# Rework of how the per-row factor vector `q_row` is exponentiated on the Scalar engine, with the waits around it

A Trainium2 kernel in raw Bass, reviewed for correctness before it was run.

## The reference

~~~python
import numpy as np
import jax
import jax.numpy as jnp
def _softmax(x, axis=-1):
    return jax.nn.softmax(x, axis=axis)
def _gelu(x):
    return jax.nn.gelu(x, approximate=True)
def _silu(x):
    return jax.nn.silu(x)
def _sigmoid(x):
    return jax.nn.sigmoid(x)
def _layernorm(x, axis=-1, eps=1e-05):
    m = jnp.mean(x, axis=axis, keepdims=True)
    v = jnp.var(x, axis=axis, keepdims=True)
    return (x - m) / jnp.sqrt(v + eps)
def _scatter_add(tgt, idx, src, axis=0):
    return tgt.at[idx].add(src)
def _segment_sum(src, seg, n):
    return jax.ops.segment_sum(src, seg, n)
kernel_name = 'mk_adj_resnorm_d1_adj_r2_415a81'
def setup_inputs(seed: int=0):
    np.random.seed(seed)
    _w = jnp.asarray
    def _rec_inputs():
        import jax
        import jax.numpy as jnp
        _gk = jax.random.key(seed)
        x = 0.0002279 + 0.9999 * jax.random.normal(jax.random.fold_in(_gk, 1), (4096, 128), jnp.float32)
        _a = jax.random.bernoulli(jax.random.fold_in(_gk, 2), 0.00195312, (4096, 4096))
        _a = jnp.logical_or(_a, jnp.swapaxes(_a, -1, -2))
        _a = jnp.logical_or(_a, jnp.eye(4096, dtype=bool))
        adj = _a.astype(jnp.int32)
        return (x, adj)
    x, adj = _rec_inputs()
    def _L0_gnn_setup():
        import jax, jax.numpy as jnp
        import numpy as np
        N, D = (4096, 128)
        key = jax.random.key(seed)
        k1, k2, k3 = jax.random.split(key, 3)
        adj = jax.random.randint(k1, (N, N), 0, 2, dtype=jnp.int32)
        emb = jax.random.normal(k2, (N, D), dtype=jnp.float32)
        attn = jax.random.normal(k3, (2 * D, 1), dtype=jnp.float32)
        return {'adj': adj, 'emb': emb, 'attn': attn}
    _L0_gnn_all = _L0_gnn_setup()
    _L0_gnn_in = {k: v for k, v in _L0_gnn_all.items() if k in ('attn',)}
    del _L0_gnn_all
    return {'x': x, 'adj': adj, 'L0_gnn_attn': _L0_gnn_in['attn']}
def reference(x, adj, L0_gnn_attn):
    import jax
    import jax.numpy as jnp
    def _L0_gnn_ref(adj, emb, attn):
        import jax, jax.numpy as jnp
        import numpy as np
        N, D = (4096, 128)
        d = emb.shape[1]
        s_i = emb @ attn[:d]
        s_j = emb @ attn[d:]
        e = jax.nn.leaky_relu(s_i + s_j.T, negative_slope=0.2)
        neg_inf = jnp.float32(-1000000000.0)
        e = e + jnp.where(adj > 0, jnp.float32(0.0), neg_inf)
        alpha = jax.nn.softmax(e, axis=1)
        return alpha @ emb
    x = _layernorm(x + _L0_gnn_ref(adj, x, L0_gnn_attn), axis=-1)
    return x
_drawn_inputs = setup_inputs
def setup_inputs(seed=0):
    import zlib
    import numpy as np
    out = dict(_drawn_inputs(seed))
    spreads = {}
    factors = {}
    for name, (base, spread) in spreads.items():
        noise = np.random.default_rng([zlib.crc32(name.encode()), seed]).standard_normal(out[name].shape)
        drawn = base * np.exp(spread * noise) if base else spread * noise
        out[name] = jnp.asarray(drawn.astype(out[name].dtype))
    for name, factor in factors.items():
        out[name] = (out[name] * factor).astype(out[name].dtype)
    return out
~~~

## The kernel before

This version read memory that it had not written, or went out of bounds:

~~~text
RuntimeError: Attempt to read data for sbuf tensor q_row (id: 12) accessed memory that's partially uninitialized
~~~

~~~python
import concourse.bass as bass
from concourse import mybir
from contextlib import ExitStack
def gat_kernel(nc: bass.Bass, x: bass.AP, adj: bass.AP, attn: bass.AP, out: bass.AP):
    fp32 = mybir.dt.float32
    i32 = mybir.dt.int32
    u8 = mybir.dt.uint8
    u32 = mybir.dt.uint32
    ALU = mybir.AluOpType
    ACT = mybir.ActivationFunctionType
    X = mybir.AxisListType.X
    P = 128
    N, D = x.shape
    D1 = D + 1
    PITCH = D + 2
    Q = 4
    B = 32
    K = 4
    F = 2
    QC = F * B * K
    STRIPE = Q * QC
    STRIPES = N // STRIPE
    SC = F * K
    CHUNKS = STRIPES * SC
    TILES = N // P
    T = 8
    ROWS = T * P
    BLOCKS = N // ROWS
    H = 2
    UROWS = ROWS // H
    G = UROWS // B
    UNITS = STRIPES * H
    ADJ_SLOTS = 4
    BYTE_SLOTS = 4
    W_SLOTS = 8
    TURN_AT = [4, 7]
    HALVED = 2
    HC = HALVED * SC
    LAST = 5
    GROUP = 2
    SLOPE = 0.2
    EPS = 1e-5
    NEG_INF = -1e9
    LEAST = 1e-37
    MOST = 1e28
    BANK = 512
    RB = N // BANK
    S_J_COL = 2 * P
    S_I_BANK = [4, 5, 0, 1, 2, 3, 6, 7]
    adj_v = adj.rearrange("(u g a) (st q c) -> u st q a g c", g=G, a=B, q=Q, c=QC)
    xj_v = x.rearrange("(st q f b k) d -> q st b f (k d)", q=Q, f=F, b=B, k=K)
    xi_v = x.rearrange("(t p) d -> p t d", p=P)
    out_v = out.rearrange("(t p) d -> p t d", p=P)
    with ExitStack() as ctx:
        def sb(name, shape, dt):
            return ctx.enter_context(nc.sbuf_tensor(name, shape, dt))
        def sem(name):
            return ctx.enter_context(nc.semaphore(name))
        adj_in = sb("adj_in", [P, ADJ_SLOTS, G, QC], i32)
        mask_bytes = sb("mask_bytes", [P, BYTE_SLOTS, G, QC], u8)
        mask_t = sb("mask_t", [P, 2, F, ROWS, K], u8)
        weights = sb("weights", [P, W_SLOTS, ROWS], fp32)
        x_raw = sb("x_raw", [P, CHUNKS, D], fp32)
        xj = sb("xj", [P, CHUNKS, PITCH], fp32)
        q_row = sb("q_row", [P, N], fp32)
        prod = sb("prod", [P, CHUNKS, D], fp32)
        unused = sb("unused", [P, T, D], fp32)
        y = sb("y", [P, T, D], fp32)
        attn_i = sb("attn_i", [P, 1], fp32)
        attn_iw = sb("attn_iw", [P, P], fp32)
        attn_j = sb("attn_j", [P, D], fp32)
        ident = sb("ident", [P, P], fp32)
        ones = sb("ones", [P, P], fp32)
        s_j = sb("s_j", [P, CHUNKS], fp32)
        r_j = sb("r_j", [P, CHUNKS], fp32)
        d_j = sb("d_j", [P, CHUNKS], fp32)
        smax = sb("smax", [P, 2], fp32)
        shift = sb("shift", [P, 3], fp32)
        rden = sb("rden", [P, T], fp32)
        total = sb("total", [P, T], fp32)
        neg_mean = sb("neg_mean", [P, T], fp32)
        square_sum = sb("square_sum", [P, T], fp32)
        variance = sb("variance", [P, T], fp32)
        half = sb("half", [P, T], fp32)
        rstd = sb("rstd", [P, T], fp32)
        half_moments = sb("half_moments", [P, T, 6], fp32)
        moments = sb("moments", [P, T, 2], fp32)
        offset = sb("offset", [P, T], fp32)
        sig_bias = sb("sig_bias", [P, 1], fp32)
        worst = sb("worst", [P, T + 2], fp32)
        again = sb("again", [1, 1], i32)
        attn_col = sb("attn_col", [P, 1], fp32)
        attn_row = sb("attn_row", [P, D], fp32)
        s_i = sb("s_i", [P, TILES], fp32)
        neg_max = sb("neg_max", [P, 2], fp32)
        den = sb("den", [P, 2], fp32)
        deviation = sb("deviation", [P, 2], fp32)
        eps = sb("eps", [P, 1], fp32)
        xT_slot = W_SLOTS - N // ROWS
        xT = weights[:, xT_slot:, :].rearrange("p w i -> p (w i)")
        xi = prod
        rows = adj_in[:, :, :, :].rearrange("p s g c -> p s (g c)")
        adj_rows = rows[:, 0, :]
        scores = rows[:, 1, :].bitcast(fp32)
        leaky = rows[:, 2, :].bitcast(fp32)
        turned = rows[:, 3, :].bitcast(fp32)
        s_j_row = q_row
        banks = [ctx.enter_context(nc.psum_tensor(f"bank{i}", [P, BANK], fp32)) for i in range(8)]
        x_loaded = [sem(f"x_loaded{st}") for st in range(STRIPES)]
        attn_j_loaded = sem("attn_j_loaded")
        attn_loaded = sem("attn_loaded")
        first_half_loaded = sem("first_half_loaded")
        adj_loaded = [sem(f"adj_loaded{i}") for i in range(ADJ_SLOTS)]
        xi_loaded = sem("xi_loaded")
        y_free = sem("y_free")
        ident_zeroed = sem("ident_zeroed")
        consts_ready = sem("consts_ready")
        attn_wide = sem("attn_wide")
        xT_in_psum = sem("xT_in_psum")
        xT_ready = sem("xT_ready")
        s_i_in_psum = sem("s_i_in_psum")
        products_ready = sem("products_ready")
        s_j_ready = sem("s_j_ready")
        last_s_j_in_psum = sem("last_s_j_in_psum")
        first_bytes_ready = sem("first_bytes_ready")
        row_max_ready = sem("row_max_ready")
        max_turned = sem("max_turned")
        max_found = sem("max_found")
        max_spread = sem("max_spread")
        shift_ready = sem("shift_ready")
        factors_ready = sem("factors_ready")
        s_i_ready = sem("s_i_ready")
        q_ready = sem("q_ready")
        xj_scaled = sem("xj_scaled")
        bytes_ready = sem("bytes_ready")
        mask_ready = sem("mask_ready")
        weights_ready = sem("weights_ready")
        weights_used = sem("weights_used")
        tile_summed = sem("tile_summed")
        den_ready = sem("den_ready")
        rden_ready = sem("rden_ready")
        y_ready = sem("y_ready")
        total_ready = sem("total_ready")
        mean_ready = sem("mean_ready")
        squares_ready = sem("squares_ready")
        half_moments_ready = sem("half_moments_ready")
        moments_ready = sem("moments_ready")
        variance_ready = sem("variance_ready")
        rstd_ready = sem("rstd_ready")
        offset_ready = sem("offset_ready")
        out_ready = sem("out_ready")
        worst_ready = sem("worst_ready")
        worst_turned = sem("worst_turned")
        worst_found = sem("worst_found")
        again_ready = sem("again_ready")
        attn_again = sem("attn_again")
        wide_again = sem("wide_again")
        x_turned = sem("x_turned")
        x_turned_ready = sem("x_turned_ready")
        s_j_in_psum = sem("s_j_in_psum")
        s_j_row_ready = sem("s_j_row_ready")
        s_i_products = sem("s_i_products")
        adj_rows_free = sem("adj_rows_free")
        adj_rows_loaded = sem("adj_rows_loaded")
        score_step = sem("score_step")
        scores_ready = sem("scores_ready")
        probs_ready = sem("probs_ready")
        probs_turned = sem("probs_turned")
        turned_ready = sem("turned_ready")
        sum_ready = sem("sum_ready")
        row_step = sem("row_step")
        mean_again = sem("mean_again")
        squares_again = sem("squares_again")
        deviation_ready = sem("deviation_ready")
        scale_ready = sem("scale_ready")
        row_out_ready = sem("row_out_ready")
        row_stored = sem("row_stored")
        block = ctx.enter_context(nc.Block())
        @block.sync
        def _(sp):
            for st in range(STRIPES):
                for q in range(Q):
                    sp.dma_start(x_raw[B * q:B * (q + 1), st * SC:(st + 1) * SC, :].rearrange("b (f k) d -> b f (k d)", f=F),
                                 xj_v[q, st, :, :, :]).then_inc(x_loaded[st], 16)
                if st == 0:
                    sp.dma_start(attn_j[:], attn[D:2 * D, :].rearrange("d o -> o d").broadcast_to([P, D])
                                 ).then_inc(attn_j_loaded, 16)
                if st == 1:
                    sp.dma_start(attn_i[:], attn[0:D, :]).then_inc(attn_loaded, 16)
                    sp.dma_start(attn_col[:], attn[D:2 * D, :]).then_inc(attn_loaded, 16)
            def load_unit(ib, u):
                for q in range(Q):
                    sp.dma_start(adj_in[B * q:B * (q + 1), u % ADJ_SLOTS, :, :],
                                 adj_v[bass.ds(ib * H + u % H, 1), u // H, q, :, :, :].rearrange("o a g c -> (o a) g c")
                                 ).then_inc(adj_loaded[u % ADJ_SLOTS], 16)
            for g, loaded in ((slice(0, G // 2), first_half_loaded), (slice(G // 2, G), adj_loaded[0])):
                for q in range(Q):
                    sp.dma_start(adj_in[B * q:B * (q + 1), 0, g, :], adj_v[0, 0, q, :, g, :]).then_inc(loaded, 16)
            for u in range(1, ADJ_SLOTS):
                load_unit(0, u)
            for u in range(ADJ_SLOTS, UNITS):
                if u == ADJ_SLOTS:
                    sp.wait_ge(first_bytes_ready, 2)
                else:
                    sp.wait_ge(bytes_ready, u - ADJ_SLOTS)
                load_unit(0, u)
            sp.wait_ge(s_j_ready, STRIPES)
            sp.dma_start(xi[:, 0:T, :], xi_v[:, 0:T, :]).then_inc(y_free, 16)
            def load_block(ib):
                for u in range(UNITS):
                    sp.wait_ge(bytes_ready, ib * UNITS + (u - ADJ_SLOTS))
                    load_unit(ib, u)
            load_block(1)
            sp.dma_start(xi[:, T:, :], xi_v[:, T:, :]).then_inc(xi_loaded, 16)
            with sp.Fori(2, BLOCKS) as ib:
                load_block(ib)
            sp.wait_ge(again_ready, 1)
            with sp.If(sp.value_load(again[0:1, 0:1], min_val=0, max_val=1) > 0):
                sp.dma_start(attn_row[:], attn[0:D, :].rearrange("d o -> o d").broadcast_to([P, D])).then_inc(attn_again, 16)
                with sp.Fori(0, TILES) as t:
                    sp.wait_ge(adj_rows_free, t + 1)
                    sp.dma_start(adj_rows, adj[bass.ds(t * P, P), :]).then_inc(adj_rows_loaded, 16)
        @block.gpsimd
        def _(pool):
            nc.gpsimd.memset(ident[:], 0.0).then_inc(ident_zeroed, 1)
            nc.gpsimd.memset(ones[:], 1.0)
            nc.gpsimd.memset(half[:], -0.5)
            nc.gpsimd.memset(sig_bias[:], -100.0)
            nc.gpsimd.memset(eps[:], EPS)
            nc.gpsimd.memset(worst[:], 0.0).then_inc(worst_ready, 1)
            pool.wait_ge(ident_zeroed, 1)
            nc.gpsimd.affine_select(out=ident[:], in_=ident[:], compare_op=ALU.not_equal, fill=1.0, base=0,
                                    pattern=[[-1, P]], channel_multiplier=1).then_inc(consts_ready, 1)
            def statistics(call, t0, n):
                g = slice(t0, t0 + n)
                pool.wait_ge(total_ready, call + 1)
                nc.gpsimd.tensor_scalar(neg_mean[:, g], total[:, g], -1.0 / D, 0.0,
                                        ALU.mult, ALU.add).then_inc(mean_ready, 1)
                pool.wait_ge(squares_ready, call + 1)
                nc.gpsimd.tensor_scalar(variance[:, g], square_sum[:, g], 1.0 / D, EPS,
                                        ALU.mult, ALU.add).then_inc(variance_ready, 1)
                pool.wait_ge(variance_ready, call + 1)
                nc.gpsimd.tensor_tensor(rstd[:, g], variance[:, g], half[:, g], ALU.pow).then_inc(rstd_ready, 1)
                pool.wait_ge(rstd_ready, call + 1)
                nc.gpsimd.tensor_tensor(offset[:, g], neg_mean[:, g], rstd[:, g], ALU.mult).then_inc(offset_ready, 1)
            for ib in range(BLOCKS - 1):
                statistics(ib, 0, T)
            half_n = half[:, 0:GROUP]
            for g in range(T // GROUP):
                v = slice(g * GROUP, (g + 1) * GROUP)
                pool.wait_ge(moments_ready, (g + 1) * GROUP)
                nc.gpsimd.tensor_scalar(variance[:, v], moments[:, v, 1], 1.0, EPS,
                                        ALU.mult, ALU.add)
                nc.gpsimd.tensor_scalar(neg_mean[:, v], moments[:, v, 0], -1.0, 0.0,
                                        ALU.mult, ALU.add).then_inc(variance_ready, 1)
                pool.wait_ge(variance_ready, BLOCKS + g)
                nc.gpsimd.tensor_tensor(rstd[:, v], variance[:, v], half_n, ALU.pow).then_inc(rstd_ready, 1)
                pool.wait_ge(rstd_ready, BLOCKS + g)
                nc.gpsimd.tensor_tensor(offset[:, v], neg_mean[:, v], rstd[:, v], ALU.mult).then_inc(offset_ready, 1)
        @block.scalar
        def _(act):
            for m in range(CHUNKS // K):
                act.wait_ge(xT_in_psum, m + 1)
                nc.scalar.copy(xT[:, m * BANK:(m + 1) * BANK], banks[m % 4][:, :]).then_inc(xT_ready, 1)
            act.wait_ge(shift_ready, 1)
            nc.scalar.activation(d_j[:], s_j[:], ACT.Exp, bias=shift[:, 1:2], scale=SLOPE).then_inc(factors_ready, 1)
            nc.scalar.activation(r_j[:], s_j[:], ACT.Exp, bias=shift[:, 0:1], scale=1 - SLOPE)
            nc.scalar.activation(xj[:, :, D], s_j[:], ACT.Exp, bias=shift[:, 1:2], scale=SLOPE)
            q_row_v = q_row[:, :].rearrange("p (st q f b k) -> p st f k q b", q=Q, f=F, b=B, k=K)
            def s_i_piece(rb):
                act.wait_ge(s_i_in_psum, rb + 1)
                nc.scalar.activation(q_row_v[:, rb // F, rb % F, :, :, :],
                                     banks[S_I_BANK[rb]][:, :].rearrange("p (k q b) -> p k q b", k=K, q=Q),
                                     ACT.Relu, bias=shift[:, 2:3]).then_inc(s_i_ready, 1)
            def q_factors(first, last):
                act.wait_ge(s_i_ready, last // BANK)
                nc.scalar.activation(q_row[:, first:last], q_row[:, first:last], ACT.Exp,
                                     scale=SLOPE - 1).then_inc(q_ready, 1)
            for rb in range(ROWS // BANK):
                s_i_piece(rb)
                q_factors(rb * BANK, (rb + 1) * BANK)
            for rb in range(ROWS // BANK, RB):
                s_i_piece(rb)
            def to_bytes(ib, st, first=False):
                for h in range(H):
                    u = st * H + h
                    if first and u == 0:
                        continue
                    act.wait_ge(adj_loaded[u % ADJ_SLOTS], 16 * Q * (ib * (UNITS // ADJ_SLOTS) + u // ADJ_SLOTS + 1))
                    if not first:
                        act.wait_ge(mask_ready, ib * UNITS + (u - BYTE_SLOTS + 1))
                    nc.scalar.activation(mask_bytes[:, u % BYTE_SLOTS, :, :], adj_in[:, u % ADJ_SLOTS, :, :],
                                         ACT.Sigmoid, bias=sig_bias[:], scale=200.0).then_inc(bytes_ready, 1)
            def sum_rows(call, ib, t0, n):
                act.wait_ge(y_ready, ib * T + (t0 + n))
                for t in range(t0, t0 + n):
                    last = nc.scalar.activation(unused[:, t, :], y[:, t, :], ACT.Identity, accum_out=total[:, t:t + 1])
                last.then_inc(total_ready, 1)
            def sum_squares(call, t0, n):
                act.wait_ge(mean_ready, call + 1)
                for t in range(t0, t0 + n):
                    last = nc.scalar.activation(unused[:, t, :], y[:, t, :], ACT.Square, bias=neg_mean[:, t:t + 1],
                                                accum_out=square_sum[:, t:t + 1])
                last.then_inc(squares_ready, 1)
            def normalise(call, ib, t0, n):
                act.wait_ge(offset_ready, call + 1)
                for t in range(t0, t0 + n):
                    last = nc.scalar.activation(y[:, t, :], y[:, t, :], ACT.Identity, bias=offset[:, t:t + 1],
                                                scale=rstd[:, t:t + 1])
                last.then_inc(out_ready, 1)
                act.wait_ge(out_ready, call + 1)
                act.wait_ge(xi_loaded, 16)
                act.dma_start(out_v[:, bass.ds(ib * T + t0, n), :], y[:, t0:t0 + n, :]).then_inc(y_free, 16)
            to_bytes(0, 0, first=True)
            to_bytes(0, 1, first=True)
            to_bytes(0, 2)
            q_factors(ROWS, N)
            to_bytes(0, 3)
            with act.Fori(1, BLOCKS) as ib:
                to_bytes(ib, 0)
                to_bytes(ib, 1)
                sum_rows(ib - 1, ib - 1, 0, T)
                to_bytes(ib, 2)
                sum_squares(ib - 1, 0, T)
                to_bytes(ib, 3)
                normalise(ib - 1, ib - 1, 0, T)
            ib = BLOCKS - 1
            for g in range(T // GROUP):
                normalise(ib + g, ib, g * GROUP, GROUP)
            act.wait_ge(y_free, 16 * (1 + ib + T // GROUP))
            act.wait_ge(again_ready, 1)
            with act.If(act.value_load(again[0:1, 0:1], min_val=0, max_val=1) > 0):
                for m in range(TILES // 4):
                    act.wait_ge(x_turned, m + 1)
                    nc.scalar.copy(turned[:, m * BANK:(m + 1) * BANK], banks[m % 4][:, :]).then_inc(x_turned_ready, 1)
                for rb in range(RB):
                    act.wait_ge(s_j_in_psum, rb + 1)
                    nc.scalar.copy(s_j_row[:, rb * BANK:(rb + 1) * BANK], banks[rb][:, :]).then_inc(s_j_row_ready, 1)
                with act.Fori(0, TILES) as t:
                    act.wait_ge(scores_ready, t + 1)
                    nc.scalar.activation(scores, scores, ACT.Exp, bias=neg_max[:, 1:2],
                                         accum_out=den[:, 0:1]).then_inc(probs_ready, 1)
                    for m in range(CHUNKS // 4):
                        act.wait_ge(probs_turned, t * (CHUNKS // 4) + (m + 1))
                        nc.scalar.copy(turned[:, m * BANK:(m + 1) * BANK], banks[m % 4][:, :]).then_inc(turned_ready, 1)
                    act.wait_ge(mean_again, t + 1)
                    nc.scalar.activation(unused[:, 0, :], y[:, 0, :], ACT.Square, bias=neg_mean[:, 0:1],
                                         accum_out=square_sum[:, 0:1]).then_inc(squares_again, 1)
                    act.wait_ge(squares_again, t + 1)
                    nc.scalar.activation(deviation[:, 0:1], square_sum[:, 0:1], ACT.Sqrt, bias=eps[:],
                                         scale=1.0 / D).then_inc(deviation_ready, 1)
                    act.wait_ge(scale_ready, t + 1)
                    nc.scalar.activation(y[:, 1, :], y[:, 0, :], ACT.Identity, bias=offset[:, 0:1],
                                         scale=deviation[:, 1:2]).then_inc(row_out_ready, 1)
                    act.wait_ge(row_out_ready, t + 1)
                    act.dma_start(out[bass.ds(t * P, P), :], y[:, 1, :]).then_inc(row_stored, 16)
                    act.wait_ge(row_stored, 16 * t + 16)
        @block.vector
        def _(dve):
            dve.wait_ge(attn_j_loaded, 16)
            for st in range(STRIPES):
                if st < STRIPES - 1:
                    dve.wait_ge(x_loaded[st], 16 * Q)
                    c = slice(st * SC, (st + 1) * SC)
                    nc.vector.tensor_tensor(prod[:, c, :], x_raw[:, c, :], attn_j[:].unsqueeze(1).broadcast_to([P, SC, D]),
                                            ALU.mult).then_inc(products_ready, 1)
                if st >= 1:
                    c = slice((st - 1) * SC, st * SC)
                    dve.wait_ge(products_ready, st)
                    nc.vector.reduce_sum(s_j[:, c], prod[:, c, :], X).then_inc(s_j_ready, 1)
                if st == 1:
                    dve.wait_ge(attn_loaded, 32)
                    dve.wait_ge(consts_ready, 1)
                    nc.vector.tensor_scalar(attn_iw[:], ones[:], attn_i[:], None, ALU.mult).then_inc(attn_wide, 1)
            def first_bytes(half):
                g = slice(half * G // 2, (half + 1) * G // 2)
                dve.wait_ge(adj_loaded[0] if half else first_half_loaded, 16 * Q)
                nc.vector.tensor_scalar(mask_bytes[:, 0, g, :], adj_in[:, 0, g, :], 0.0, None,
                                        ALU.is_gt).then_inc(first_bytes_ready, 1)
            first_bytes(0)
            dve.wait_ge(last_s_j_in_psum, 1)
            nc.vector.tensor_copy(s_j[:, CHUNKS - SC:CHUNKS], banks[7][:, S_J_COL:S_J_COL + SC]).then_inc(s_j_ready, 1)
            dve.wait_ge(s_j_ready, STRIPES)
            nc.vector.reduce_max(smax[:, 0:1], s_j[:], X).then_inc(row_max_ready, 1)
            dve.wait_ge(max_turned, 1)
            nc.vector.reduce_max(smax[0:1, 1:2], banks[7][0:1, 0:P], X).then_inc(max_found, 1)
            first_bytes(1)
            dve.wait_ge(max_spread, 1)
            nc.vector.tensor_scalar(shift[:, 0:1], banks[7][:, P:P + 1], SLOPE - 1, None, ALU.mult)
            nc.vector.tensor_scalar(shift[:, 1:2], banks[7][:, P:P + 1], -SLOPE, None, ALU.mult)
            nc.vector.tensor_copy(shift[:, 2:3], banks[7][:, P:P + 1]).then_inc(shift_ready, 1)
            def scale_xj(st):
                c = slice(st * SC, (st + 1) * SC)
                nc.vector.tensor_tensor(xj[:, c, 0:D], x_raw[:, c, :], d_j[:, c].unsqueeze(2).broadcast_to([P, SC, D]),
                                        ALU.mult).then_inc(xj_scaled, 1)
            def turn_unit(ib, st, h, first=False):
                u = st * H + h
                if first:
                    dve.wait_ge(first_bytes_ready, 2)
                else:
                    dve.wait_ge(bytes_ready, ib * UNITS + u)
                src = mask_bytes[:, u % BYTE_SLOTS, :, :].bitcast(u32).rearrange("p g (f w) -> p g f w", w=B)
                dst = mask_t[:, st % 2, :, :, :].rearrange("p f i k -> p f (i k)").bitcast(u32)
                nc.vector.transpose(dst[:, :, h * UROWS:(h + 1) * UROWS].rearrange("p f (g a) -> p g f a", a=B),
                                    src).then_inc(mask_ready, 1)
            def residual(ib, final=False):
                dve.wait_ge(y_free, 16 * ib + 16)
                for t in range(T):
                    if t < T - 1:
                        dve.wait_ge(tile_summed, ib * (T - 1) + (t + 1))
                    else:
                        dve.wait_ge(weights_used, ib * CHUNKS + CHUNKS)
                    nc.vector.tensor_scalar(rden[:, t:t + 1], banks[t][:, D:D1], LEAST, None, ALU.max).then_inc(den_ready, 1)
                    dve.wait_ge(den_ready, ib * T + (t + 1))
                    nc.vector.reciprocal(rden[:, t:t + 1], rden[:, t:t + 1]).then_inc(rden_ready, 1)
                    dve.wait_ge(rden_ready, ib * T + (t + 1))
                    nc.vector.scalar_tensor_tensor(y[:, t, :], banks[t][:, 0:D], rden[:, t:t + 1],
                                                   xi[:, bass.ds(ib * T + t, 1), :].rearrange("p o d -> p (o d)"),
                                                   ALU.mult, ALU.add).then_inc(y_ready, 1)
                    if final:
                        dve.wait_ge(y_ready, ib * T + (t + 1))
                        nc.vector.bn_stats(half_moments[:, t, :], y[:, t, :]).then_inc(half_moments_ready, 1)
                        dve.wait_ge(half_moments_ready, t + 1)
                        nc.vector.bn_aggr(moments[:, t, :], half_moments[:, t, :]).then_inc(moments_ready, 1)
                dve.wait_ge(worst_ready, ib + 1)
                nc.vector.tensor_tensor(worst[:, 0:T], worst[:, 0:T], rden[:], ALU.max).then_inc(worst_ready, 1)
            def weigh(ib, c, rows, first=False):
                if not first or c >= W_SLOTS:
                    dve.wait_ge(weights_used, ib * CHUNKS + (c - W_SLOTS + 1))
                nc.vector.scalar_tensor_tensor(
                    weights[:, c % W_SLOTS, rows], q_row[:, bass.ds(ib * ROWS + rows.start, rows.stop - rows.start)],
                    r_j[:, c:c + 1], mask_t[:, c // SC % 2, c % SC // K, rows, c % K],
                    ALU.max, ALU.mult).then_inc(weights_ready, 1)
            def stripe(ib, st, first=False, final=False):
                dve.wait_ge(mask_ready, ib * UNITS + (st + 1) * H)
                for s in range(SC):
                    c = st * SC + s
                    weigh(ib, c, slice(0, ROWS), first)
                    if s in TURN_AT and not (final and st == STRIPES - 1):
                        dve.wait_ge(weights_ready, ib * CHUNKS + (st * SC + HC))
                        if st + 1 < STRIPES:
                            turn_unit(ib, st + 1, TURN_AT.index(s))
                        else:
                            turn_unit(ib + 1, 0, TURN_AT.index(s))
                    if first and s == 2 and st + 1 < STRIPES:
                        scale_xj(st + 1)
                    if not first and c == W_SLOTS - LAST - 1:
                        residual(ib - 1)
            for st in range(HALVED):
                for h in range(H):
                    if st == 0:
                        turn_unit(0, 0, h, first=h == 0)
                        if h == 0:
                            dve.wait_ge(factors_ready, 1)
                            scale_xj(0)
                        dve.wait_ge(q_ready, h + 1)
                    dve.wait_ge(mask_ready, st * H + h + 1)
                    for s in range(SC):
                        if st == 0 and h == 0 and s == xT_slot:
                            dve.wait_ge(s_i_in_psum, RB)
                        weigh(0, st * SC + s, slice(h * UROWS, (h + 1) * UROWS), first=True)
                        if h == 0 and s == SC // 2:
                            scale_xj(st + 1)
                        if h == 1 and s in TURN_AT:
                            if st >= 1:
                                dve.wait_ge(weights_ready, 2 * st * SC)
                            turn_unit(0, st + 1, TURN_AT.index(s))
            for st in range(HALVED, STRIPES):
                stripe(0, st, first=True)
            dve.wait_ge(q_ready, ROWS // BANK + 1)
            with dve.Fori(1, BLOCKS - 1) as ib:
                for st in range(STRIPES):
                    stripe(ib, st)
            for st in range(STRIPES):
                stripe(BLOCKS - 1, st, final=True)
            residual(BLOCKS - 1, final=True)
            dve.wait_ge(worst_ready, BLOCKS + 1)
            nc.vector.reduce_max(worst[:, T:T + 1], worst[:, 0:T], X).then_inc(worst_found, 1)
            dve.wait_ge(worst_turned, 1)
            nc.vector.reduce_max(worst[0:1, T + 1:T + 2], banks[0][0:1, 0:P], X).then_inc(worst_found, 1)
            dve.wait_ge(worst_found, 2)
            nc.vector.tensor_scalar(again[:], worst[0:1, T + 1:T + 2], MOST, None, ALU.is_gt).then_inc(again_ready, 1)
            dve.wait_ge(again_ready, 1)
            with dve.If(dve.value_load(again[0:1, 0:1], min_val=0, max_val=1) > 0):
                dve.wait_ge(attn_again, 16)
                nc.vector.tensor_scalar(attn_iw[:], ones[:], attn_col[:], None, ALU.mult).then_inc(wide_again, 1)
                nc.vector.tensor_tensor(leaky.rearrange("p (t d) -> p t d", t=TILES), xi[:],
                                        attn_row[:].unsqueeze(1).broadcast_to([P, TILES, D]),
                                        ALU.mult).then_inc(s_i_products, 1)
                dve.wait_ge(s_i_products, 1)
                nc.vector.reduce_sum(s_i[:], leaky.rearrange("p (t d) -> p t d", t=TILES), X).then_inc(adj_rows_free, 1)
                dve.wait_ge(adj_rows_free, 1)
                dve.wait_ge(s_j_row_ready, RB)
                with dve.Fori(0, TILES) as t:
                    nc.vector.tensor_scalar(scores, s_j_row[:], s_i[:, bass.ds(t, 1)], None, ALU.add).then_inc(score_step, 1)
                    dve.wait_ge(score_step, t * 4 + 1)
                    nc.vector.scalar_tensor_tensor(leaky, scores, SLOPE, scores, ALU.mult, ALU.max).then_inc(score_step, 1)
                    dve.wait_ge(score_step, t * 4 + 2)
                    dve.wait_ge(adj_rows_loaded, 16 * t + 16)
                    nc.vector.tensor_scalar(scores, adj_rows, 0.0, NEG_INF, ALU.is_le, ALU.mult).then_inc(adj_rows_free, 1)
                    dve.wait_ge(adj_rows_free, t + 2)
                    nc.vector.tensor_tensor(scores, scores, leaky, ALU.add).then_inc(score_step, 1)
                    dve.wait_ge(score_step, t * 4 + 3)
                    nc.vector.reduce_max(neg_max[:, 0:1], scores, X).then_inc(score_step, 1)
                    dve.wait_ge(score_step, t * 4 + 4)
                    nc.vector.tensor_scalar(neg_max[:, 1:2], neg_max[:, 0:1], -1.0, None, ALU.mult).then_inc(scores_ready, 1)
                    dve.wait_ge(sum_ready, t + 1)
                    nc.vector.reciprocal(den[:, 1:2], den[:, 0:1]).then_inc(row_step, 1)
                    dve.wait_ge(row_step, t * 4 + 1)
                    nc.vector.scalar_tensor_tensor(y[:, 0, :], banks[4][:, 0:D], den[:, 1:2],
                                                   xi[:, bass.ds(t, 1), :].rearrange("p o d -> p (o d)"),
                                                   ALU.mult, ALU.add).then_inc(row_step, 1)
                    dve.wait_ge(row_step, t * 4 + 2)
                    nc.vector.reduce_sum(total[:, 0:1], y[:, 0, :], X).then_inc(row_step, 1)
                    dve.wait_ge(row_step, t * 4 + 3)
                    nc.vector.tensor_scalar(neg_mean[:, 0:1], total[:, 0:1], -1.0 / D, None, ALU.mult).then_inc(mean_again, 1)
                    dve.wait_ge(deviation_ready, t + 1)
                    nc.vector.reciprocal(deviation[:, 1:2], deviation[:, 0:1]).then_inc(row_step, 1)
                    dve.wait_ge(row_step, t * 4 + 4)
                    nc.vector.tensor_tensor(offset[:, 0:1], neg_mean[:, 0:1], deviation[:, 1:2],
                                            ALU.mult).then_inc(scale_ready, 1)
                    dve.wait_ge(row_stored, 16 * t + 16)
        @block.tensor
        def _(pe):
            pe.wait_ge(consts_ready, 1)
            for m in range(CHUNKS // K):
                if m % F == 0:
                    pe.wait_ge(x_loaded[m // F], 16 * Q)
                if m >= 4:
                    pe.wait_ge(xT_ready, m - 3)
                for k in range(K):
                    last = nc.tensor.transpose(banks[m % 4][:, k * P:(k + 1) * P], x_raw[:, m * K + k, :], ident[:])
                last.then_inc(xT_in_psum, 1)
            def s_i_piece(rb):
                nc.tensor.matmul(banks[S_I_BANK[rb]][:, :], attn_iw[:], xT[:, rb * BANK:(rb + 1) * BANK],
                                 start=True, stop=True).then_inc(s_i_in_psum, 1)
            pe.wait_ge(attn_wide, 1)
            pe.wait_ge(xT_ready, 1)
            s_i_piece(0)
            pe.wait_ge(xT_ready, CHUNKS // K)
            for s in range(SC):
                c = CHUNKS - SC + s
                last = nc.tensor.matmul(banks[7][:, S_J_COL + s:S_J_COL + s + 1], xT[:, c * P:(c + 1) * P],
                                        attn_col[:], start=True, stop=True)
            last.then_inc(last_s_j_in_psum, 1)
            pe.wait_ge(row_max_ready, 1)
            nc.tensor.transpose(banks[7][0:1, 0:P], smax[:, 0:1], ident[:]).then_inc(max_turned, 1)
            s_i_piece(1)
            pe.wait_ge(max_found, 1)
            nc.tensor.matmul(banks[7][:, P:P + 1], ones[0:1, :], smax[0:1, 1:2], start=True, stop=True).then_inc(max_spread, 1)
            for rb in range(2, RB):
                if S_I_BANK[rb] == 7:
                    pe.wait_ge(shift_ready, 1)
                s_i_piece(rb)
            pe.wait_ge(s_i_ready, RB)
            def product(c, t):
                return nc.tensor.matmul(banks[t][:, 0:D1], weights[:, c % W_SLOTS, t * P:(t + 1) * P],
                                        xj[:, c, 0:D1], start=(c == 0), stop=(c == CHUNKS - 1))
            def row_block(ib, first=False):
                for c in range(HC if first else 0, CHUNKS - LAST):
                    if first and c % SC == 0:
                        pe.wait_ge(xj_scaled, c // SC + 1)
                    pe.wait_ge(weights_ready, ib * CHUNKS + (HC + c + 1))
                    for t in range(T):
                        if c == 0:
                            pe.wait_ge(y_ready, (ib - 1) * T + (t + 1))
                        last = product(c, t)
                    last.then_inc(weights_used, 1)
                for t in range(T):
                    for c in range(CHUNKS - LAST, CHUNKS):
                        if t == 0:
                            pe.wait_ge(weights_ready, ib * CHUNKS + (HC + c + 1))
                        last = product(c, t)
                        if t == T - 1:
                            last.then_inc(weights_used, 1)
                    if t < T - 1:
                        last.then_inc(tile_summed, 1)
            for st in range(HALVED):
                pe.wait_ge(xj_scaled, st + 1)
                for h in range(H):
                    for s in range(SC):
                        pe.wait_ge(weights_ready, (st * H + h) * SC + s + 1)
                        for t in range(h * T // H, (h + 1) * T // H):
                            last = product(st * SC + s, t)
                        if h == H - 1:
                            last.then_inc(weights_used, 1)
            row_block(0, first=True)
            with pe.Fori(1, BLOCKS) as ib:
                row_block(ib)
            pe.wait_ge(worst_found, 1)
            nc.tensor.transpose(banks[0][0:1, 0:P], worst[:, T:T + 1], ident[:]).then_inc(worst_turned, 1)
            pe.wait_ge(again_ready, 1)
            with pe.If(pe.value_load(again[0:1, 0:1], min_val=0, max_val=1) > 0):
                for m in range(TILES // 4):
                    if m >= 4:
                        pe.wait_ge(x_turned_ready, m - 3)
                    for k in range(4):
                        last = nc.tensor.transpose(banks[m % 4][:, k * P:(k + 1) * P], xi[:, m * 4 + k, :], ident[:])
                    last.then_inc(x_turned, 1)
                pe.wait_ge(x_turned_ready, TILES // 4)
                pe.wait_ge(wide_again, 1)
                for rb in range(RB):
                    nc.tensor.matmul(banks[rb][:, :], attn_iw[:], turned[:, rb * BANK:(rb + 1) * BANK],
                                     start=True, stop=True).then_inc(s_j_in_psum, 1)
                pe.wait_ge(s_j_row_ready, RB)
                with pe.Fori(0, TILES) as t:
                    pe.wait_ge(probs_ready, t + 1)
                    for m in range(CHUNKS // 4):
                        if m >= 4:
                            pe.wait_ge(turned_ready, t * (CHUNKS // 4) + (m - 3))
                        for k in range(4):
                            c = m * 4 + k
                            last = nc.tensor.transpose(banks[m % 4][:, k * P:(k + 1) * P],
                                                       scores[:, c * P:(c + 1) * P], ident[:])
                        last.then_inc(probs_turned, 1)
                    pe.wait_ge(turned_ready, t * (CHUNKS // 4) + CHUNKS // 4)
                    for c in range(CHUNKS):
                        last = nc.tensor.matmul(banks[4][:, 0:D], turned[:, c * P:(c + 1) * P], xi[:, c, :],
                                                start=(c == 0), stop=(c == CHUNKS - 1))
                    last.then_inc(sum_ready, 1)
_INS = ['x', 'adj', 'L0_gnn_attn']
def kernel(**inputs):
    import numpy as _np
    import concourse.bacc as _bacc
    from concourse import mybir as _mybir
    from concourse.bass_utils import run_bass_kernel_spmd as _run
    nc = _bacc.Bacc("TRN2", target_bir_lowering=False, num_devices=1)
    arrays, args = {}, []
    for name in _INS:
        a = _np.ascontiguousarray(inputs[name])
        arrays[f"in_{name}_dram"] = a
        args.append(nc.dram_tensor(f"in_{name}_dram", a.shape, _mybir.dt.from_np(a.dtype), kind="ExternalInput").ap())
    args.append(nc.dram_tensor("out_0_dram", (4096, 128), _mybir.dt.float32, kind="ExternalOutput").ap())
    gat_kernel(nc, *args)
    r = _run(nc, [arrays], core_ids=[0])
    return r.results[0]["out_0_dram"]
~~~

## The change

The kernel computes one graph-attention layer with a residual and a layer norm, writing each weight as `max(q_i, r_j) * mask` with `d_j` folded into the scaled features. The row factors come from `s_i` pieces held in PSUM, which the Scalar engine scatters into natural node order in `q_row` and then exponentiates in place. This version writes all pieces of the first row block, waits once, and exponentiates that block in two halves of `UROWS`, so that the Vector engine can start the first half-unit early. The other rows are exponentiated later in one instruction, once every piece has been written.

~~~diff
--- before.py
+++ after.py
@@ -272,14 +272,15 @@
                 nc.scalar.activation(q_row_v[:, rb // F, rb % F, :, :, :],
                                      banks[S_I_BANK[rb]][:, :].rearrange("p (k q b) -> p k q b", k=K, q=Q),
                                      ACT.Relu, bias=shift[:, 2:3]).then_inc(s_i_ready, 1)
             def q_factors(first, last):
-                act.wait_ge(s_i_ready, last // BANK)
                 nc.scalar.activation(q_row[:, first:last], q_row[:, first:last], ACT.Exp,
                                      scale=SLOPE - 1).then_inc(q_ready, 1)
             for rb in range(ROWS // BANK):
                 s_i_piece(rb)
-                q_factors(rb * BANK, (rb + 1) * BANK)
+            act.wait_ge(s_i_ready, ROWS // BANK)
+            for h in range(H):
+                q_factors(h * UROWS, (h + 1) * UROWS)
             for rb in range(ROWS // BANK, RB):
                 s_i_piece(rb)
             def to_bytes(ib, st, first=False):
                 for h in range(H):
@@ -313,8 +314,9 @@
                 act.dma_start(out_v[:, bass.ds(ib * T + t0, n), :], y[:, t0:t0 + n, :]).then_inc(y_free, 16)
             to_bytes(0, 0, first=True)
             to_bytes(0, 1, first=True)
             to_bytes(0, 2)
+            act.wait_ge(s_i_ready, RB)
             q_factors(ROWS, N)
             to_bytes(0, 3)
             with act.Fori(1, BLOCKS) as ib:
                 to_bytes(ib, 0)
@@ -466,9 +468,9 @@
                                 dve.wait_ge(weights_ready, 2 * st * SC)
                             turn_unit(0, st + 1, TURN_AT.index(s))
             for st in range(HALVED, STRIPES):
                 stripe(0, st, first=True)
-            dve.wait_ge(q_ready, ROWS // BANK + 1)
+            dve.wait_ge(q_ready, H + 1)
             with dve.Fori(1, BLOCKS - 1) as ib:
                 for st in range(STRIPES):
                     stripe(ib, st)
             for st in range(STRIPES):
~~~

## The check

The check is the build for the chip, then a run in the instruction-level simulator with its race detector on. The run must end, and the outputs must be finite and agree with the reference within bounds. The ways it can end:

A. it passes
B. a data race: two accesses to the same memory (SBUF, PSUM or DRAM) that nothing orders, a PSUM bank conflict among them
C. a semaphore race: a wait that different increments can meet, or an increment or clear that is not ordered with a wait and can change what the wait sees
D. deadlock or hang: instructions wait on each other for ever, whether the build finds the cycle, the simulator stops, or the run times out
E. NaN or inf turns up in an output or on the way
F. wrong values: finite, but they differ from the reference by more than the check allows
G. a read of memory that was never written or still holds another tile's data, or an access out of bounds
H. the build refuses the kernel: no space, an operand or instruction that the hardware rules do not allow, or a check of the builder such as low-precision accumulation
I. the chip stops the program with an error

## The review, before the run

**q_row initialisation (the changed area).** `q_row_v` has the layout `(st q f b k)`, so piece `rb` fills stripe `rb//2` at columns `q*256 + f*128 + b*4 + k`. Piece 0 covers columns 0-127, 256-383, 512-639 and 768-895; piece 1 covers the rest of 0-1023. The old `q_factors(0, 512)` ran after piece 0 alone and met two unwritten runs.

Now both pieces come first, then `act.wait_ge(s_i_ready, ROWS // BANK)` waits for 2, then the ranges 0-511 and 512-1023 are exponentiated. Pieces 2 to 7 fill 1024-4095 completely. `act.wait_ge(s_i_ready, RB)` waits for 8 before `q_factors(ROWS, N)`. Every column is written before it is read.

**q_ready.** It gets H = 2 increments and then 1. DVE waits `h + 1` before half `h`, and `weigh` reads rows `h*512` to `h*512+511`, which match. `dve.wait_ge(q_ready, H + 1)` waits for 3 before block 1 reads rows from 1024 on. The late exponentiation touches no row that block 0 reads.

**New order and deadlock.** ACT now needs piece 1 before its first `q_ready`. PE issues piece 1 after `row_max_ready`, which precedes `shift_ready`, and ACT has already waited for `shift_ready`. No cycle appears. Piece 7 waits for `shift_ready` because it uses bank 7, and no PE piece waits for ACT to empty one.

**xT inside weights slots 4-7.** DVE waits `s_i_in_psum` at RB = 8 before it writes slot 4, and it waited `last_s_j_in_psum` earlier. Both PE readers of xT are covered.

**PSUM.** Banks 0-3 are reused for pieces 2-5 after `xT_ready` 8. Bank 7 passes through `last_s_j_in_psum`, `row_max_ready`, `max_turned`, `max_found`, `max_spread` and `shift_ready` in turn. Products start after `s_i_ready` 8. Each `banks[t]` holds a single group, started at c = 0, and the next block waits for `y_ready`.

**weights_ready / weights_used.** The halved part gives 32 increments for 16 chunks, so chunk c ends at `HC + c + 1`, as PE waits. `weights_used` is 16 + 11 + 5 = 32 per first block. A slot is rewritten after count `c - 7`. Safe.

**Adjacency and mask buffers.** DVE converts unit 0, so `bytes_ready` after unit (ib, u) is `8*ib + u`. The SP wait `ib*UNITS + (u - 4)` and DVE's turn wait both match. `mask_ready` after a unit is `8*ib + u + 1`, and ACT waits for the unit four back. The `mask_t` halves are rewritten only after `weights_ready` shows stripe st-1 consumed.

**Residual and output.** DVE's `y_free` needs 16, 32, 48, 64: the xi load plus one store per earlier block. ACT's final wait is 16*8 = 128, which is 1 load + 3 + 4 stores. `offset_ready`, `variance_ready` and `rstd_ready` total 3 + 4. `xi[:, T:]` reaches DVE through ACT's `xi_loaded` wait before the store that raises `y_free`.

**Factors.** `r_j` and `xj[:, :, D]` carry no increment of their own. DVE reads `r_j` after `q_ready`, and PE reads the column after `s_i_ready` 8; both increments belong to later ACT instructions.

**Layout and numerics.** The 32x32 turn yields partition `(q b)`, matching `x_raw` chunk order. `q_i*d_j` and `exp(s_j - M)` reproduce both leaky branches divided by the row bound. With s near ±42 the smallest factors are about 1e-29 to 1e-36, still normal fp32. Each row has a self-loop and about 17 neighbours, so `rden` should stay well below `MOST` and the fallback should be skipped.

**Least trusted place.** DVE's `scale_xj(0)` runs after `factors_ready`, which the `d_j` instruction raises, while ACT may still write `xj[:, :, D]`. The bytes are disjoint (columns 0-127 against column 128) but interleaved at PITCH 130. Only a coarse overlap test would object.

Chances: A 86%, B 4%, C 2%, D 2%, E 1%, F 2%, G 2%, H 1%, I 0%.

Forecast: A

## The result

The version passed the check.

## Why

The earlier run decides the main point. It stopped with "Attempt to read data for sbuf tensor q_row (id: 12) accessed memory that's partially uninitialized".

`q_row_v` stores a bank's columns in node order, `(st q f b k)`. Piece 0 therefore fills columns 0-127, 256-383, 512-639 and 768-895. Piece 1 fills the other four runs of 0-1023. The old loop exponentiated 0-511 after piece 0 alone, while 128-255 and 384-511 were unwritten.

The effective change is small. `UROWS` is 1024 / 2 = 512, equal to `BANK`, so the two halves are the same column ranges as before. `H + 1` and `ROWS // BANK + 1` are both 3, and the old `last // BANK` for the last call was already `RB` = 8. Only the order of piece 1 and the first exponential changed, with the first wait raised from 1 to `ROWS // BANK` = 2. Moving the exponentials without raising that wait would leave the read of piece 1's columns without a semaphore (not run).

**Rows 1024-4095.** Pieces 2 to 7 fill them, and `act.wait_ge(s_i_ready, RB)` stands before `q_factors(ROWS, N)`. Block 0 reads only columns 0-1023, so this late write meets no reader. Block 1 starts behind `dve.wait_ge(q_ready, H + 1)`. With a wait of 2 there, block 1 would still stand behind `bytes_ready` for units 6 and 7, which ACT converts after this exponential, so the order would rest on ACT's in-order completion instead of on `q_ready` (not run).

**No cycle.** ACT now needs piece 1 before its first `q_ready`. In PE's code, `s_i_piece(1)` follows `pe.wait_ge(row_max_ready, 1)` and precedes `pe.wait_ge(max_found, 1)`. In ACT's code, `act.wait_ge(shift_ready, 1)` precedes every piece. PE therefore issues piece 1 before the shift exists, without needing anything from ACT beyond the `xT` copies, which ACT does first. Had piece 1 been issued late, behind a wait on `q_ready` or `weights_ready`, a cycle could have formed (not run).

**xT under the weights.** `xT` occupies slots 4-7. DVE waits `dve.wait_ge(s_i_in_psum, RB)` at `s == xT_slot`, before it first writes slot 4. PE's pieces 2 to 7 come behind `xT_ready`, `row_max_ready`, `max_found` and, for bank 7, `shift_ready`; none of them waits on weights.

**PSUM reuse.** Products overwrite the banks that held the pieces. `pe.wait_ge(s_i_ready, RB)` puts all eight ACT reads first. The same wait covers `xj[:, :, D]`, written earlier on ACT without an increment of its own.

**Interleaved writes to `xj`.** DVE's `scale_xj(0)` writes columns 0-127 of chunks 0-7 and ACT writes column 128 of every chunk. The bytes are disjoint, and the passing run raised no race.

The evidence does not say whether the fallback branch ran, since the value of `again` is not printed. It also does not test the other waits one by one; their safety rests on the counts. No time or error margin is shown.

## On a chip

The pass leaves open the ScalarE accuracy on silicon: the Trainium skill's "ScalarE: Activation LUTs" page measures `exp` off by up to 165 ULP, and no chip run is shown. It also leaves open whether `r_j` and `xj[:, :, D]`, which carry no increment of their own, have landed when a later ACT instruction's semaphore fires; the code relies on in-order completion there.

## The review in hindsight

The forecast was right. The deciding step was writing out the column runs of piece 0, "columns 0-127, 256-383, 512-639 and 768-895", and seeing that the half 0-511 needs both pieces. That explains the earlier error and closes it by a count of 2.

The review then followed the new dependence on piece 1 through PE's order and found no cycle. This was the only new way to hang that the change brought.

Two weak spots remain. It did not notice that `UROWS` equals `BANK` and that `H` equals `ROWS // BANK`, which shows that several edited lines leave the numbers unchanged. Its phrase "no PE piece waits for ACT to empty one" is loose: every piece waits on `xT_ready`, and pieces 2 to 5 reuse banks that ACT emptied. That is harmless, because ACT makes those copies before it waits for `shift_ready`.

The place it trusted least, `scale_xj(0)`, was code the change did not touch, and its own argument of disjoint bytes held. It said nothing about the code inside the fallback branch.

## What to carry to other kernels

When a producer writes through a rearranged view and a consumer reads contiguous ranges, write out which columns each producer instruction fills, and check that the wait covers every one that the range needs; a count stands for particular producers where their increments arrive in a fixed order, or where it takes the total of all the increments that can have arrived. A count that looks natural, one bank for one half, can be wrong even where both have 512 columns. After moving a consumer behind a later producer, follow the producer's engine in code order to see that nothing before it waits for the consumer, directly or through another engine.
